# A change to a kernel

A Trainium2 kernel in raw Bass. Each change is traced through the code before it is run; then its result is given, and at the end why.

## The inputs

From the reference program:

~~~python
kernel_name = 'mk_gps_d2_gnn_r16_e1eab3'
~~~

The reference program's inputs, by name, type and shape:

~~~text
x: float32 [3125, 256]
src: int32 [50000]
dst: int32 [50000]
edge_weight: float32 [50000]
L0_gnn_W1: float32 [256, 256]
L0_gnn_b1: float32 [256]
L0_gnn_W2: float32 [256, 256]
L0_gnn_b2: float32 [256]
L0_mix_w_qkv: float32 [768, 256, 5]
L0_mix_bn_gamma: float32 [768]
L0_mix_bn_beta: float32 [768]
L0_mix_w_dw: float32 [768, 1, 5]
L0_mix_w_pw: float32 [768, 32, 1]
L0_mix_w_res: float32 [256, 512, 1]
L0_mix_b_res: float32 [256]
L0_ffn_Wr: float32 [256, 8]
L0_ffn_br: float32 [8]
L0_ffn_W1: float32 [8, 256, 512]
L0_ffn_b1: float32 [8, 512]
L0_ffn_W2: float32 [8, 512, 256]
L0_ffn_b2: float32 [8, 256]
L0_ffn_gamma: float32 [256]
L0_ffn_beta: float32 [256]
L1_gnn_W1: float32 [256, 1024]
L1_gnn_b1: float32 [1024]
L1_gnn_W2: float32 [1024, 256]
L1_gnn_b2: float32 [256]
L1_mix_kln_weight: float32 [8, 1, 32]
L1_mix_kln_bias: float32 [8, 1, 32]
L1_mix_vln_weight: float32 [8, 1, 32]
L1_mix_vln_bias: float32 [8, 1, 32]
L1_ffn_gate_w: float32 [256, 16]
L1_ffn_gate_b: float32 [16]
L1_ffn_w1: float32 [16, 256, 512]
L1_ffn_b1: float32 [16, 512]
L1_ffn_w2: float32 [16, 512, 256]
L1_ffn_b2: float32 [16, 256]
L1_ffn_gamma: float32 [256]
L1_ffn_beta: float32 [256]
~~~

## The kernel

This version passes the check below. Parts that the changes do not touch are left out, as marked.

~~~python
import math
from contextlib import ExitStack
import numpy as np
import concourse.bass as bass
from concourse import mybir
F32 = mybir.dt.float32
I32 = mybir.dt.int32
U32 = mybir.dt.uint32
BF16 = mybir.dt.bfloat16
ALU = mybir.AluOpType
ACT = mybir.ActivationFunctionType
AX = mybir.AxisListType
ds = bass.ds
P = 128
N = 3125
D = 256
KD = D // P
E = 50000
U = 5
T = -(-N // P)
NP = T * P
NI = T // U
TAIL = N - (T - 1) * P
assert T % U == 0
C = 4
GE = C * P
B = 4
G = -(-E // (GE * B)) * B
GB = G // B
W = 96
MAXR = -(-N // W)
NA = NP + P
BIG = 16384.0
CH = U * P
HALF = CH // 2
NCH = NP // CH
TD = 3 * D
KQ = TD // P
HID1 = 1024
# ... lines 40 to 48 stand in the diff
class Asked:
# ... lines 50 to 60 left out
class Chain:
    def __init__(self, engine, semaphore):
        self.engine, self.semaphore = engine, semaphore
        self.before, self.n, self.base = 0, 0, None
    def __call__(self, instruction):
        instruction.then_inc(self.semaphore, 1)
        self.n += 1
        at = self.before + self.n
        self.engine.wait_ge(self.semaphore, at if self.base is None else self.base + at)
    def enter(self, i, per):
        self.before, self.n, self.per, self.base = self.before + self.n, 0, per, i * per
    def leave(self, times):
        assert self.n == self.per, (self.n, self.per)
        self.before, self.n, self.base = self.before + self.per * times, 0, None
def kernel_body(nc, A, out):
    with ExitStack() as ctx:
        def sb(name, shape, dt=F32):
            return ctx.enter_context(nc.sbuf_tensor(name, shape, dt))
        semaphores = {}
        def S(name):
            if name not in semaphores:
# ... lines 82 to 89 stand in the diff
        ones = sb("ones", [P, P])
# ... lines 91 to 108 stand in the diff
        nm = sb("nm", [P, T])
# ... lines 110 to 119 stand in the diff
            for n in sizes:
                found.append(work[:, at:at + n])
                at += n
            assert at <= NWORK, at
# ... lines 124 to 130 stand in the diff
        srow = mflat[0:G, 0:GE].bitcast(I32)
        drow = mflat[0:G, GE:2 * GE].bitcast(I32)
        wrow = mflat[0:G, 2 * GE:3 * GE]
# ... lines 134 to 156 stand in the diff
        gb0 = v3(gb0_, D)
        wr = v3(f0r_[:, 0:KD * E0], E0)
        r0 = v3(f0r_[:, KD * E0:KD * E0 + 10 * E0], E0)
# ... lines 160 to 166 stand in the diff
        kv = v3(kvp_[:, 0:D], P)
        kt1, kt2 = v3(kvp_[:, D:2 * D], P), v3(kvp_[:, 2 * D:3 * D], P)
# ... lines 169 to 180 stand in the diff
            eng.wait_ge(S("stages"), 5 * k)
        def col(ap, t):
            return ap[:, ds(t, 1)]
        def tile_of(ap, t):
            return ap[:, ds(t, 1), :].rearrange("p a b -> p (a b)")
# ... lines 186 to 202 left out
        def root_of(fn, ap, scale=1.0):
# ... lines 204 to 241 left out
                        after(i, u, i * U + u)
# ... lines 243 to 249 stand in the diff
                    a, b = (rs, nm) if table is None else table
                    nc.scalar.activation(tile_of(MB, t), tile_of(X, t), ACT.Identity, bias=col(b, t),
                                         scale=col(a, t)).then_inc(S(s + "_mb"), 1)
# ... lines 253 to 265 left out
        def gather_pool(pool, s, dram, n0, b):
            for q in range(B):
# ... lines 268 to 271 left out
                nc.gpsimd.sem_inc(S("idxs_seen"), 1)
                for j in range(C):
                    nc.gpsimd.indirect_dma_start(
                        out=gath[:, q, j, :], out_offset=None, in_=dram,
                        in_offset=bass.IndirectOffsetOnAxis(ap=idxs[:, q, j:j + 1], axis=0),
# ... lines 277 to 292 left out
        def windows(s, g, h, weighted):
            for j in range(C):
                at = rel[:, ds(g, 1), j:j + 1].rearrange("p a c -> p (a c)")
# ... lines 296 to 354 left out
        def slot(u):
            return PS[:, u % 4, 0:D]
        def slot_free(t, u):
            return t + 1 + {0: 4, 4: 1}.get(u, 0)
        def bank(u):
            return PS[:, u, 0:D]
        def up_pe(pe, s, c, weights, rhs, at0, units):
            for m, w in enumerate(weights):
                for h in range(2):
                    n = m * 2 + h
                    pe.wait_ge(S(s + "_upfree"), at0 + n + 1)
                    for k in range(KD):
                        ins = nc.tensor.matmul(PS[:, 4 + n % 4, 0:HALF], w[k], rhs(k, c * CH + h * HALF),
                                               start=k == 0, stop=k == KD - 1)
                    ins.then_inc(S(s + "_up"), 1)
        def up_act(act, s, c, units, at0, func, bias, into):
            for m in range(units // 2):
                for h in range(2):
                    n = m * 2 + h
                    act.wait_ge(S(s + "_up"), at0 + n + 1)
# ... lines 375 to 396 stand in the diff
            def load(dst, src, name):
                sp.dma_start(dst, src).then_inc(S(name), 16)
            sp.wait_ge(S("padded"), 4)
# ... lines 400 to 408 left out
            sp.wait_ge(S("bd_zero"), 1)
# ... lines 410 to 413 left out
            load(bres_, A["b_res"].partition_broadcast(P), "w_mix")
# ... lines 415 to 420 stand in the diff
            load(brow_[0:1, 0:D], row(A["g0_b1"]), "w_g0")
# ... lines 422 to 427 left out
            sp.wait_ge(S("routed"), 1)
# ... lines 429 to 448 left out
            stage_end(sp, 7)
# ... lines 450 to 472 stand in the diff
            sp.wait_ge(S("out"), 16 * (NI + 1))
        @block.gpsimd
        def _(pool):
# ... lines 476 to 478 left out
            nc.gpsimd.memset(X[:, T - 1, :], 0.0).then_inc(S("padded"), 1)
            nc.gpsimd.memset(bd_, 0.0).then_inc(S("bd_zero"), 1)
            nc.gpsimd.memset(ident[:, :], 0.0).then_inc(S("pool_set"), 1)
            nc.gpsimd.memset(valid[:, :], 1.0).then_inc(S("pool_set"), 1)
            nc.gpsimd.memset(blockones[:, :], 0.0).then_inc(S("pool_set"), 1)
            pool.wait_ge(S("pool_set"), 3)
            nc.gpsimd.affine_select(out=ident[:, :], in_=ident[:, :], compare_op=ALU.not_equal, fill=1.0,
                                    base=0, pattern=[[-1, P]], channel_multiplier=1).then_inc(S("consts"), 1)
            nc.gpsimd.affine_select(out=valid[:, :], in_=valid[:, :], compare_op=ALU.is_ge, fill=0.0,
                                    base=N - 1, pattern=[[-P, T]], channel_multiplier=-1).then_inc(S("consts"), 1)
            for q in range(4):
                pool.wait_ge(S("consts"), q + 2)
                nc.gpsimd.memset(blockones[32 * q:32 * q + 32, 32 * q:32 * q + 32], 1.0).then_inc(S("consts"), 1)
            pool.wait_ge(S("consts"), 6)
            nc.gpsimd.memset(ones[:, :], 1.0).then_inc(S("consts"), 1)
            nc.gpsimd.memset(zeros[:, :], 0.0).then_inc(S("consts"), 1)
# ... lines 495 to 500 stand in the diff
            stage_end(pool, 1)
# ... lines 502 to 507 left out
            stage_end(pool, 6)
# ... lines 509 to 514 stand in the diff
            root_of(fn, rs[:, :])
# ... lines 516 to 520 left out
            ln_tiles_act(act, "l0", scaled=True)
            act.wait_ge(S("gram"), 1)
            nc.scalar.activation(gram, PS[:, 5:7, 0:D], ACT.Copy).then_inc(S("gram_sb"), 1)
# ... lines 524 to 554 left out
            nc.scalar.activation(sc[:, 2, :], sc[:, 1, :], ACT.Sqrt).then_inc(S("m0_n4"), 1)
# ... lines 556 to 562 stand in the diff
                    act.wait_ge(S("n0_mm"), t + 1)
                    nc.scalar.activation(stg[:, u, :, :], XNT[:, :, ds(t * P, P)], ACT.Copy)\
                        .then_inc(S("n0_stg"), 1)
# ... lines 566 to 572 stand in the diff
            root_of(fn, rs[:, :])
            ln_tiles_act(act, "f0")
# ... lines 575 to 578 left out
            nc.scalar.sem_inc(S("f0_upfree"), 4)
# ... lines 580 to 586 left out
            epilogue_act(act, "f0z")
# ... lines 588 to 594 stand in the diff
                act.wait_ge(S("m1_c"), t + 1)
                nc.scalar.activation(csq, zb, ACT.Square).then_inc(S("m1_sq"), 1)
# ... lines 597 to 600 left out
            nc.scalar.sem_inc(S("g1_upfree"), 4)
# ... lines 602 to 606 left out
            root_of(fn, rs[:, :])
# ... lines 608 to 627 stand in the diff
                    ins = nc.tensor.transpose(PS[:, q, j * P:j * P + G], rows[:, j * P:(j + 1) * P], ident[0:G, 0:G])
# ... lines 629 to 631 left out
            nc.tensor.transpose(PS[0:1, 3, P:P + G], gb2[:, 1:2], ident[0:G, 0:G]).then_inc(S("tab_t"), 1)
# ... lines 633 to 637 left out
            ln_tiles_pe(pe, "l0", scaled=True)
# ... lines 639 to 701 left out
            nc.tensor.sem_inc(S("n0_mm"), U)
            pe.wait_ge(S("w_g0"), 16 * 4)
            pe.wait_ge(S("n0_brow"), 1)
            with pe.Fori(0, NI) as i:
                for u in range(U):
# ... lines 707 to 713 stand in the diff
                        nc.tensor.matmul(bank(u), stg[:, u, k, :], w1t[:, k, :], start=False, stop=False)
# ... lines 715 to 718 left out
            ln_tiles_pe(pe, "f0")
# ... lines 720 to 744 left out
            ln_tiles_pe(pe, "l1")
# ... lines 746 to 769 left out
            with pe.Fori(0, NCH) as c:
# ... lines 771 to 773 left out
                for u in range(U):
                    pe.wait_ge(S("g1_dfree"), slot_free(c * U + u, u))
# ... lines 776 to 781 left out
                                               start=False, stop=k == 7)
# ... lines 783 to 789 stand in the diff
                for k in range(KD):
                    ins = nc.tensor.matmul(PS[:, u, D:D + E1], stg2[:, u, k, :], gate[:, k, :],
# ... lines 792 to 826 stand in the diff
            fn = Asked(v, S("asked"), S("answered"))
# ... lines 828 to 833 left out
            v.sem_inc(S("tab_rows"), 2)
            ch(nc.vector.tensor_reduce(out=gb2[:, 1:2], in_=mf, axis=AX.X, op=ALU.max))
# ... lines 836 to 842 stand in the diff
            ch(nc.vector.tensor_copy(base0[:, :], PS[0:1, 3, 0:G]))
# ... lines 844 to 862 left out
            ch(nc.vector.tensor_tensor(lo, lo, n2, ALU.mult))
# ... lines 864 to 870 stand in the diff
            nc.vector.tensor_scalar(sc[:, 7, 0:KD], PS[:, 7, 0:KD], 1.0 / N, None, ALU.mult).then_inc(S("gram_sb"), 1)
# ... lines 872 to 877 left out
            v.sem_inc(S("bn_zz"), 1)
# ... lines 879 to 961 left out
            with v.Fori(0, NI) as i:
# ... lines 963 to 968 left out
                for u in range(U):
# ... lines 970 to 973 left out
                    nc.vector.scalar_tensor_tensor(out=tile_of(MB, t), in0=tile_of(MB, t), scalar=0.2,
                                                   in1=tile_of(MB, t), op0=ALU.mult, op1=ALU.max).then_inc(S("n0_y"), 1)
# ... lines 976 to 984 left out
                ch(ins)
# ... lines 986 to 992 stand in the diff
            nc.vector.tensor_scalar(ysum, ysum, 1.0 / N, None, ALU.mult).then_inc(S("f0_ysum"), 1)
# ... lines 994 to 1024 left out
            v.sem_inc(S("f0_w2s"), 1)
            nc.vector.sem_inc(S("f0_dfree"), U)
            with v.Fori(0, NCH) as c:
                for u in range(U):
                    t = c * U + u
                    v.wait_ge(S("f0_dn"), t + 1 + U)
                    nc.vector.tensor_tensor(tile_of(MB, t), tile_of(MB, t), slot(u), ALU.add)\
# ... lines 1032 to 1038 stand in the diff
            nc.vector.tensor_scalar(rel[:, 0:G, :], rel0[:, :, :], 0.0, None, ALU.add)
# ... lines 1040 to 1049 left out
            ch(nc.vector.tensor_reduce(out=dinvc[:, :], in_=diag, axis=AX.X, op=ALU.add))
# ... lines 1051 to 1057 stand in the diff
            def mixer1_dve(t, q):
                z8 = v3(zb, HC)
                if q == 0:
# ... lines 1061 to 1066 left out
                    nc.vector.tensor_tensor(z8, z8, mean, ALU.subtract).then_inc(S("m1_c"), 1)
# ... lines 1068 to 1103 left out
            nc.vector.sem_inc(S("g1_dfree"), U)
            with v.Fori(0, NCH) as c:
                for u in range(U):
                    t = c * U + u
                    v.wait_ge(S("g1_dn"), t + 1)
                    nc.vector.tensor_copy(stg1[:, u, :, :], XNT[:, :, ds(t * P, P)]).then_inc(S("g1_stg"), 1)
                for u in range(U):
                    t = c * U + u
                    v.wait_ge(S("g1_dn"), t + 1 + U)
                    nc.vector.tensor_tensor(tile_of(X, t), tile_of(X, t), slot(u), ALU.add)\
# ... lines 1114 to 1120 stand in the diff
                nc.vector.tensor_copy(stg2[:, u, :, :], XNT[:, :, ds(t * P, P)]).then_inc(S("f1_stg"), 1)
                v.wait_ge(S("f1_gate"), t + 1 + U)
                nc.vector.tensor_copy(tile_of(lg, t), PS[:, u, D:D + E1]).then_inc(S("f1_lg"), 1)
            ln_tiles_dve(v, "f1", extra=gate_dve)
# ... lines 1125 to 1131 left out
            p1, p2, i1, i2 = (sc[:, k, :] for k in (2, 3, 4, 5))
            fn.ask(nc.vector.tensor_tensor(sc[:, 0, :], top[:, :, 1], top[:, :, 0], ALU.subtract))
            ch(nc.vector.tensor_scalar(p1, sc[:, 1, :], 1.0, None, ALU.add))
            ch(nc.vector.reciprocal(p1, p1))
# ... lines 1136 to 1179 stand in the diff
    from concourse.bass_utils import run_bass_kernel_spmd
# ... lines 1181 to 1183 left out
    def by_partition(v):
        return np.swapaxes(v.reshape(*v.shape[:-1], -1, P), -1, -2)
    laid = {
# ... lines 1187 to 1193 left out
        "f0_w2": a["L0_ffn_W2"], "f0_b2": a["L0_ffn_b2"], "f0_gamma": a["L0_ffn_gamma"], "f0_beta": a["L0_ffn_beta"],
# ... lines 1195 to 1201 stand in the diff
    nc = bacc.Bacc("TRN2", target_bir_lowering=False, num_devices=1)
# ... lines 1203 to 1208 left out
~~~

## The check

Each version is built for the chip and then run in the instruction-level simulator with its race detector on. The run must end, and the outputs must be finite and agree with the reference within bounds. A version can fail by a data race, a semaphore race, a deadlock, NaN or inf, wrong values, a read of memory that it has not written, or a refusal by the build. The simulator fills memory that was never written with NaN and refuses most reads of bytes that still belong to an earlier tile. The race detector takes semaphore waits and drains, with what follows from them, as order. Queue order serves between TensorE's matmuls and transposes, except in the row-tile case below; on another engine it does not order a compute instruction's write after an earlier compute instruction's read, whatever the distance. It also counts as data races, when nothing orders them, two engines on one PSUM bank and 32-partition quadrant, reads included; two matmuls from different row tiles of one tiling mode into one bank and quadrant; and two Pool instructions in which different Q7 cores both read or both write the same 16 partitions, the cores being counted from each operand's start partition. A wait on an engine's compute instruction covers its earlier compute instructions. Most reads of SBUF or PSUM bytes last written under another tensor's name are refused, padding included.

## Change 1, to the kernel above

~~~diff
--- before.py
+++ after.py
@@ -40,9 +40,13 @@
 F0, E0 = 512, 8
 F1, E1 = 512, 16
 TOPK = 2
+TILES1 = (TOPK * N + E1 * (P - 1)) // P
+PAIRS = -(-TILES1 // 2)
+SLOTS = 2 * PAIRS * P
 HC = 32
 HEADS = D // HC
 CAPACITY = float(math.ceil(N * 1.25 / E0))
+NORMS = ("l0", "f0", "f0z", "l1", "f1", "f1z")
 MAXNORM = float(np.float32(1.0 - 1e-5))
 ATANH_MAX = math.atanh(MAXNORM)
 TINY = 1e-30
@@ -82,8 +86,9 @@
                 semaphores[name] = ctx.enter_context(nc.semaphore(name))
             return semaphores[name]
         X = sb("X", [P, T, D])
-        XNT = sb("XNT", [P, KD, NP])
-        ACC = sb("ACC", [P, KD + 1, NA])
+        big = sb("big", [P, KD * NP + (KD + 1) * NA])
+        XNT = big[:, 0:KD * NP].rearrange("p (k n) -> p k n", k=KD)
+        ACC = big[:, KD * NP:KD * NP + (KD + 1) * NA].rearrange("p (k n) -> p k n", k=KD + 1)
         MB = sb("MB", [P, T, D])
         ident = sb("ident", [P, P])
         iota = sb("iota", [P, W])
@@ -91,18 +96,20 @@
         zeros = sb("zeros", [P, P])
         ones16 = sb("ones16", [P, P], BF16)
         blockones = sb("blockones", [P, P])
-        idx = sb("idx", [P, G, C], I32)
-        rel0 = sb("rel0", [P, G, C])
-        rel = sb("rel", [P, G + 1, C])
-        ewt = sb("ewt", [P, G + 1, C])
+        before = sb("before", [P, P])
+        pcol = sb("pcol", [P, 2])
+        tables = sb("tables", [P, 4, (G + 1) * C])
+        def table(k):
+            return tables[:, k, :].rearrange("p (g c) -> p g c", c=C)
+        idx = table(0)[:, 0:G, :].bitcast(I32)
+        rel0 = table(1)[:, 0:G, :]
+        rel = table(2)
+        ewt = table(3)
         base0 = sb("base0", [1, G], I32)
         base = sb("base", [1, G], I32)
         rounds = sb("rounds", [1, 1], I32)
         farthest = sb("farthest", [1, 1])
         idxs = sb("idxs", [P, B, C], I32)
-        gath = sb("gath", [P, B, C, D])
-        oh = sb("oh", [P, 2, C, W])
-        oh16 = sb("oh16", [P, 2, C, W], BF16)
         st = sb("st", [P, T, 6])
         mv = sb("mv", [P, T, 2])
         rs = sb("rs", [P, T])
@@ -110,10 +117,11 @@
         sc = sb("sc", [P, 8, T])
         valid = sb("valid", [P, T])
         dinvc = sb("dinvc", [P, T])
-        NWORK = 14720
+        NWORK = 20640
         work = sb("work", [P, NWORK])
         PS = ctx.enter_context(nc.psum_tensor("PS", [P, 8, 512], F32))
         xn_dram = nc.dram_tensor("xn_table", (NP, D), F32).ap()
+        xe_dram = nc.dram_tensor("expert_rows", (SLOTS + TOPK * P, D), F32).ap()
         xs_dram = nc.dram_tensor("xs_table", (NP, D), F32).ap()
         def areas(*sizes, start=0):
             at, found = start, []
@@ -124,7 +132,11 @@
             return found
         def v3(ap, b):
             return ap.rearrange("p (a b) -> p a b", b=b)
-        gflat = gath[:, :, :, :].rearrange("p s c d -> p (s c d)")
+        gflat, oh_, oh16_ = areas(B * C * D, 2 * C * W, C * W)
+        gath = gflat.rearrange("p (s c d) -> p s c d", s=B, c=C)
+        oh = oh_.rearrange("p (s c w) -> p s c w", s=2, c=C)
+        oh16 = oh16_.bitcast(BF16).rearrange("p (s c w) -> p s c w", s=2, c=C)
+        GATHER = B * C * D + 3 * C * W
         xb = v3(gflat[:, 0:U * D], D)
         hb = v3(gflat[:, U * D:2 * U * D], D)
         mflat = MB[:, :, :].rearrange("p t d -> p (t d)")
@@ -134,23 +146,23 @@
         sf, df, rf, mf = (mflat[0:G, k * GE:(k + 1) * GE] for k in range(3, 7))
         gb2 = mflat[0:G, 7 * GE:7 * GE + 4]
         H0T_, wc_, bd_, wres_, hh_, ks_, hsq_, ssq_, osq_, oo_, ff_, dw_, bn_, bres_ = areas(
-            KD * NP, KD * TD, KQ * P, 4 * D, 10 * P, 2 * P, KQ * P, KQ * P, 4 * P, 4 * P, 3 * P, KQ, 6 * KQ, D)
+            KD * NP, KD * TD, KQ * P, 4 * D, 10 * P, 2 * P, KQ * P, KQ * P, 4 * P, 4 * P, 3 * P, KQ, 6 * KQ, D, start=GATHER)
         H0T, wc, bd, wres = v3(H0T_, NP), v3(wc_, TD), v3(bd_, P), v3(wres_, D)
         hh = v3(hh_, P)
-        ks, hsq, ssq, osq, oo, ff, bn = (v3(a, P) for a in (ks_, hsq_, ssq_, osq_, oo_, ff_, bn_)) if False else (
+        ks, hsq, ssq, osq, oo, ff, bn = (
             v3(ks_, P), v3(hsq_, P), v3(ssq_, P), v3(osq_, P), v3(oo_, P), v3(ff_, P), v3(bn_, KQ))
         rr = v3(ssq_[:, 0:4 * P], P)
         bng, bnb, bns, bnt, bnu, bnm = (bn[:, i, :] for i in range(6))
         gram = v3(hh_[:, 0:KD * D], D)
-        zz, = areas(KD * TD, start=KD * NP + KD * TD + KQ * P + 4 * D + 10 * P)
+        zz, = areas(KD * TD, start=GATHER + KD * NP + KD * TD + KQ * P + 4 * D + 10 * P)
         zz = v3(zz, TD)
         msum = dw_[:, 0:0]
-        w1t_, w2t_, stg_, ust_, brow_ = areas(KD * D, KD * D, U * D, U * D, 3 * D)
+        w1t_, w2t_, stg_, ust_, brow_ = areas(KD * D, KD * D, U * D, U * D, 3 * D, start=GATHER)
         w1t, w2t = v3(w1t_, D), v3(w2t_, D)
         stg = stg_.rearrange("p (u k n) -> p u k n", u=U, k=KD)
         ust = ust_.rearrange("p (u k n) -> p u k n", u=U, k=KD)
         f0w1_, f0w2_, f0h_, f0b1_, f0row_, gb0_, f0r_ = areas(
-            TOPK * KD * F0, TOPK * 4 * D, TOPK * 4 * CH, TOPK * 4, 3 * D, 2 * D, 200)
+            TOPK * KD * F0, TOPK * 4 * D, TOPK * 4 * CH, TOPK * 4, 3 * D, 2 * D, 200, start=GATHER)
         f0w1 = f0w1_.rearrange("p (e k f) -> p e k f", e=TOPK, k=KD)
         f0w2 = f0w2_.rearrange("p (e k f) -> p e k f", e=TOPK, k=4)
         f0h = f0h_.rearrange("p (e k f) -> p e k f", e=TOPK, k=4)
@@ -160,7 +172,7 @@
         ysum = f0r_[:, 120:122]
         wexp = f0r_[:, 122:124]
         g1w1_, g1w2_, g1h_, g1b1_, g1row_, kvp_, vwb_, kwc_, z_, = areas(
-            KD * HID1, 8 * D, 8 * CH, 8, D, 4 * D, 2 * D, 8, 4 * D)
+            KD * HID1, 8 * D, 8 * CH, 8, D, 4 * D, 2 * D, 8, 4 * D, start=GATHER)
         g1w1, g1w2, g1h = v3(g1w1_, HID1), v3(g1w2_, D), v3(g1h_, CH)
         zb, csq = z_[:, 0:D], z_[:, D:2 * D]
         hst = v3(z_[:, 2 * D:2 * D + 4 * HEADS], HEADS)
@@ -169,12 +181,34 @@
         vwb, vbb = v3(vwb_[:, 0:D], P), v3(vwb_[:, D:2 * D], P)
         stg1 = gflat[:, 0:U * D].rearrange("p (u k n) -> p u k n", u=U, k=KD)
         stg2 = gflat[:, 2 * U * D:3 * U * D].rearrange("p (u k n) -> p u k n", u=U, k=KD)
-        e_w1_, e_w2_, e_h_, e_b1_, e_b2_, gb1_, gate_, grow_, lg_, wt_, top_, topi_ = areas(
-            2 * KD * F1, 2 * 4 * D, 4 * CH, 4 * E1, D, 2 * D, KD * E1, E1, T * E1, T * E1, T * 8, T * 8)
-        e_w1 = e_w1_.rearrange("p (s k f) -> p s k f", s=2, k=KD)
-        e_w2 = e_w2_.rearrange("p (s k f) -> p s k f", s=2, k=4)
-        e_h, gb1, gate = v3(e_h_, CH), v3(gb1_, D), v3(gate_, E1)
-        lg, wt, top, topi = v3(lg_, E1), v3(wt_, E1), v3(top_, 8), v3(topi_, 8).bitcast(U32)
+        e_w1 = big[:, 0:E1 * KD * F1].rearrange("p (e k f) -> p e k f", e=E1, k=KD)
+        e_w2_, = areas(E1 * 4 * D)
+        e_w2 = e_w2_.rearrange("p (e k f) -> p e k f", e=E1, k=4)
+        FREE1 = E1 * 4 * D
+        gate_, grow_ = areas(KD * E1, E1, start=GATHER)
+        gate = v3(gate_, E1)
+        lg_, o1_, o2_, cnt_, rk_, top_, topi_ = areas(*[T * E1] * 5, T * 8, T * 8, start=FREE1)
+        lg, o1, o2, cnt, rk = (v3(a, E1) for a in (lg_, o1_, o2_, cnt_, rk_))
+        top, topi = v3(top_, 8), v3(topi_, 8).bitcast(U32)
+        sct_, = areas(3 * D, start=FREE1 + 5 * T * E1 + 16 * T)
+        sct = v3(sct_, D)
+        NTILE = 2 * PAIRS
+        xs_, xt_, eh_, eht_, ys_, b3_, sel_, eji_, slots_ = areas(
+            2 * D, 2 * D, 2 * F1, 2 * F1, 2 * D, (F1 + D) // 2, P, NTILE, 2 * T, start=FREE1)
+        xs, xt, ys = v3(xs_, D), xt_.rearrange("p (s k n) -> p s k n", s=2, k=KD), v3(ys_, D)
+        eh, eht = v3(eh_, F1), eht_.rearrange("p (s k n) -> p s k n", s=2, k=4)
+        b3 = b3_.bitcast(BF16)
+        sel = v3(sel_.bitcast(BF16), P)
+        eji = eji_.bitcast(I32)
+        slots = v3(slots_.bitcast(I32), T)
+        wide = v3(eh_, E1)
+        nt_, ts_, te_ = (st[:, :, :].rearrange("p a b -> p (a b)")[:, k * E1:(k + 1) * E1] for k in range(3))
+        tflat = tables[:, :, :].rearrange("p a b -> p (a b)")
+        bf_, bg_ = (tflat[:, k * (F1 + D):(k + 1) * (F1 + D)] for k in range(2))
+        ej_ = tflat[:, 2 * (F1 + D):2 * (F1 + D) + NTILE]
+        cmb_, gb1_ = areas(U * TOPK * D, 2 * D)
+        cmb = cmb_.rearrange("p (u k d) -> p u k d", u=U, k=TOPK)
+        gb1 = v3(gb1_, D)
         block = ctx.enter_context(nc.Block())
         def stage_end(eng, k):
             eng.drain().then_inc(S("stages"), 1)
@@ -243,7 +277,7 @@
         def ln_tiles_act(act, s, table=None, scaled=False, free=None):
             nc.scalar.sem_inc(S(s + "_free"), U)
             if table is None:
-                act.wait_ge(S(s + "_nm"), 1)
+                act.wait_ge(S("norms"), NORMS.index(s) + 1)
             with act.Fori(0, NI) as i:
                 for u in range(U):
                     t = i * U + u
@@ -375,22 +409,23 @@
                     nc.scalar.activation(into(m)[:, h * HALF:(h + 1) * HALF], PS[:, 4 + n % 4, 0:HALF], func,
                                          bias=bias(m)).then_inc(S(s + "_upfree"), 1)
         def epilogue_act(act, s):
-            act.wait_ge(S(s + "_nm"), 1)
+            act.wait_ge(S("norms"), NORMS.index(s) + 1)
             with act.Fori(0, NI) as i:
                 for u in range(U):
                     t = i * U + u
                     nc.scalar.activation(tile_of(MB, t), tile_of(MB, t), ACT.Identity, bias=col(nm, t),
-                                         scale=col(rs, t)).then_inc(S(s + "_mbn"), 1)
+                                         scale=col(rs, t)).then_inc(S("mbn"), 1)
         def epilogue_dve(v, ch, s, gb):
             with v.Fori(0, NI) as i:
                 ch.enter(i, 3)
-                v.wait_ge(S(s + "_mbn"), i * U + U)
+                v.wait_ge(S("mbn"), i * U + U + (0 if s == "f0z" else T))
                 mb = MB[:, ds(i * U, U), :]
                 xx = X[:, ds(i * U, U), :]
                 ch(nc.vector.tensor_tensor(mb, mb, gb[:, 0:1, :].to_broadcast((P, U, D)), ALU.mult))
                 ch(nc.vector.tensor_tensor(mb, mb, gb[:, 1:2, :].to_broadcast((P, U, D)), ALU.add))
                 ch(nc.vector.tensor_tensor(xx, xx, mb, ALU.add))
-                v.sem_inc(S(s + "_x"), 1)
+                if s == "f1z":
+                    v.sem_inc(S("x_final"), 1)
             ch.leave(NI)
         @block.sync
         def _(sp):
@@ -415,6 +450,10 @@
             stage_end(sp, 1)
             table_store(sp, "l0", xn_dram)
             stage_end(sp, 2)
+            for h in range(KD):
+                sp.dma_start(xe_dram.rearrange("(t p) d -> p t d", p=P)[:, :, h * P:(h + 1) * P],
+                             zeros[:, :].rearrange("p (t d) -> p t d", t=1)
+                             .to_broadcast((P, SLOTS // P + TOPK, P))).then_inc(S("slots_zero"), 16)
             stage_end(sp, 3)
             load(w1t, A["g0_w1"].rearrange("(k p) o -> p k o", p=P), "w_g0")
             load(w2t, A["g0_w2"].rearrange("(k p) o -> p k o", p=P), "w_g0")
@@ -450,23 +489,24 @@
             stage_end(sp, 8)
             load(gate, A["f1_wg"].rearrange("(k p) e -> p k e", p=P), "w_gate")
             load(grow_[0:1, :], row(A["f1_bg"]), "w_gate")
-            load(e_b1_, A["f1_b1"], "w_f1")
-            load(e_b2_[0:E1, :], A["f1_b2"], "w_f1")
-            load(gb1[:, 0, :], A["f1_gamma"].partition_broadcast(P), "w_f1")
-            load(gb1[:, 1, :], A["f1_beta"].partition_broadcast(P), "w_f1")
-            with sp.Fori(0, E1 // 2) as i:
+            load(bf_[0:E1, 0:F1], A["f1_b1"], "w_gate")
+            load(bf_[0:E1, F1:F1 + D], A["f1_b2"], "w_gate")
+            stage_end(sp, 9)
+            load(e_w1, A["f1_w1"].rearrange("e (k p) f -> p e k f", p=P), "w_f1")
+            load(e_w2, A["f1_w2"].rearrange("e (k p) f -> p e k f", p=P), "w_f1")
+            sp.wait_ge(S("f1_scattered"), 1)
+            with sp.Fori(0, PAIRS + 1) as i:
                 for k in range(2):
-                    e = i * 2 + k
-                    sp.wait_ge(S("f1_wfree"), e + 1)
-                    load(e_w1[:, k, :, :], A["f1_w1"].rearrange("e (k p) f -> e p k f", p=P)[ds(e, 1), :, :, :]
-                         .rearrange("a p k f -> (a p) k f"), f"f1_w{k}")
-                    load(e_w2[:, k, :, :], A["f1_w2"].rearrange("e (k p) f -> e p k f", p=P)[ds(e, 1), :, :, :]
-                         .rearrange("a p k f -> (a p) k f"), f"f1_w{k}")
+                    sp.wait_ge(S("f1_tx"), i * 2 + k + 1)
+                    sp.dma_start(xs[:, k, :], xe_dram[ds((i * 2 + k) * P, P), :]).then_inc(S(f"f1_xs{k}"), 16)
+            stage_end(sp, 10)
+            load(gb1[:, 0, :], A["f1_gamma"].partition_broadcast(P), "w_f1n")
+            load(gb1[:, 1, :], A["f1_beta"].partition_broadcast(P), "w_f1n")
             with sp.Fori(0, NI - 1) as i:
-                sp.wait_ge(S("f1z_x"), i + 1)
+                sp.wait_ge(S("x_final"), i + 1)
                 sp.dma_start(out[0:(T - U) * P, :].rearrange("(t p) d -> p t d", p=P)[:, ds(i * U, U), :],
                              X[:, ds(i * U, U), :]).then_inc(S("out"), 16)
-            sp.wait_ge(S("f1z_x"), NI)
+            sp.wait_ge(S("x_final"), NI)
             sp.dma_start(out[(T - U) * P:(T - 1) * P, :].rearrange("(t p) d -> p t d", p=P),
                          X[:, T - U:T - 1, :]).then_inc(S("out"), 16)
             sp.dma_start(out[(T - 1) * P:N, :], X[0:TAIL, T - 1, :]).then_inc(S("out"), 16)
@@ -495,6 +535,12 @@
             nc.gpsimd.memset(ones16[:, :], 1.0).then_inc(S("consts"), 1)
             nc.gpsimd.iota(iota[:, :], pattern=[[1, W]], base=0, channel_multiplier=0,
                            allow_small_or_imprecise_dtypes=True).then_inc(S("consts"), 1)
+            nc.gpsimd.iota(pcol[:, 0:1], pattern=[[0, 1]], base=0, channel_multiplier=1,
+                           allow_small_or_imprecise_dtypes=True).then_inc(S("consts"), 1)
+            nc.gpsimd.memset(before[:, :], 1.0).then_inc(S("consts"), 1)
+            pool.wait_ge(S("consts"), 12)
+            nc.gpsimd.affine_select(out=before[:, :], in_=before[:, :], compare_op=ALU.is_ge, fill=0.0,
+                                    base=-1, pattern=[[1, P]], channel_multiplier=-1).then_inc(S("consts"), 1)
             nc.gpsimd.memset(rel[:, :, :], -1.0).then_inc(S("consts"), 1)
             nc.gpsimd.memset(ewt[:, :, :], 0.0).then_inc(S("consts"), 1)
             nc.gpsimd.memset(ACC[:, :, :], 0.0).then_inc(S("consts"), 1)
@@ -509,6 +555,45 @@
             gather_pool_all(pool, "g1", xs_dram)
             stage_end(pool, 7)
             stage_end(pool, 8)
+            stage_end(pool, 9)
+            pool.wait_ge(S("slots_zero"), 16 * KD)
+            with pool.Fori(0, T) as t:
+                for k in range(TOPK):
+                    pool.wait_ge(S("f1_sct"), t * TOPK + k + 1)
+                    nc.gpsimd.tensor_copy(idxs[:, k, 0:1], slots[:, k, ds(t, 1)]).then_inc(S("f1_idxs"), 1)
+                    pool.wait_ge(S("f1_idxs"), t * TOPK + k + 1)
+                    pool.sem_inc(S("idxs_seen"), 1)
+                    nc.gpsimd.indirect_dma_start(
+                        out=xe_dram, out_offset=bass.IndirectOffsetOnAxis(ap=idxs[:, k, 0:1], axis=0),
+                        in_=sct[:, k, :], in_offset=None).then_inc(S(f"f1_put{k}"), 16)
+                    pool.wait_ge(S(f"f1_put{k}"), t * 16 + 16)
+                    pool.sem_inc(S("f1_sct_free"), 1)
+            nc.gpsimd.sem_inc(S("f1_scattered"), 1)
+            nc.gpsimd.sem_inc(S("f1_ys_free"), 2)
+            with pool.Fori(0, PAIRS) as i:
+                for k in range(2):
+                    pool.wait_ge(S("f1_ys"), i * 2 + k + 1)
+                    pool.sem_inc(S("idxs_seen"), 1)
+                    nc.gpsimd.dma_start(xe_dram[ds((i * 2 + k) * P, P), :], ys[:, k, :]).then_inc(S(f"f1_out{k}"), 16)
+                for k in range(2):
+                    pool.wait_ge(S(f"f1_out{k}"), i * 16 + 16)
+                    pool.sem_inc(S("f1_ys_free"), 1)
+            stage_end(pool, 10)
+            for k in range(2):
+                pool.wait_ge(S(f"f1_out{k}"), PAIRS * 16)
+            with pool.Fori(0, NI) as i:
+                for u in range(U):
+                    t = i * U + u
+                    pool.wait_ge(S("f1_cmb"), t + 1)
+                    nc.gpsimd.tensor_copy(idxs[:, 0, 0:TOPK], slots[:, :, ds(t, 1)].rearrange("p k a -> p (k a)"))\
+                        .then_inc(S("f1_idxs"), 1)
+                    pool.wait_ge(S("f1_idxs"), TOPK * T + t + 1)
+                    pool.sem_inc(S("idxs_seen"), 1)
+                    for k in range(TOPK):
+                        nc.gpsimd.indirect_dma_start(
+                            out=cmb[:, u, k, :], out_offset=None, in_=xe_dram,
+                            in_offset=bass.IndirectOffsetOnAxis(ap=idxs[:, 0, k:k + 1], axis=0),
+                        ).then_inc(S(f"f1_got{u}"), 16)
         @block.scalar
         def _(act):
             fn = Asked(act, S("asked"), S("answered"))
@@ -556,7 +641,6 @@
             act.wait_ge(S("m0_n4"), 1)
             fn.give(nc.scalar.activation(sc[:, 3, :], sc[:, 2, :], ACT.Tanh))
             act.wait_ge(S("m0_done"), 1)
-            nc.scalar.sem_inc(S("n0_ps_free"), U)
             with act.Fori(0, NI) as i:
                 for u in range(U):
                     t = i * U + u
@@ -566,7 +650,7 @@
                 for u in range(U):
                     t = i * U + u
                     act.wait_ge(S("n0_y"), t + 1)
-                    nc.scalar.activation(brow_[:, 0:D] if False else hb[:, u, :], tile_of(MB, t), ACT.Square,
+                    nc.scalar.activation(hb[:, u, :], tile_of(MB, t), ACT.Square,
                                          accum_out=col(sc[:, 1, :], t)).then_inc(S("n0_ss"), 1)
             root_of(fn, sc[:, 1, :])
             stage_end(act, 4)
@@ -588,7 +672,7 @@
             stage_end(act, 5)
             root_of(fn, ACC[:, KD, 0:NP])
             root_of(fn, rs[:, :])
-            act.wait_ge(S("l1_tab"), 1)
+            act.wait_ge(S("norms"), NORMS.index("l1") + 1)
             ln_tiles_act(act, "l1", table=(sc[:, 0, :], sc[:, 1, :]))
             stage_end(act, 6)
             with act.Fori(0, T) as t:
@@ -608,20 +692,30 @@
             ln_tiles_act(act, "f1")
             fn.take()
             fn.give(nc.scalar.activation(sc[:, 1, :], sc[:, 0, :], ACT.Exp))
-            act.wait_ge(S("w_f1"), 16 * 4)
-            nc.scalar.sem_inc(S("f1_upfree"), 4)
-            with act.Fori(0, E1 // 2) as i:
+            stage_end(act, 9)
+            with act.Fori(0, T) as t:
+                for k in range(TOPK):
+                    act.wait_ge(S("f1_sct_free"), t * TOPK + k + 1)
+                    nc.scalar.activation(sct[:, k, :], tile_of(MB, t), ACT.Copy).then_inc(S("f1_sct"), 1)
+            act.wait_ge(S("f1_scattered"), 1)
+            def copy_xt(n, k):
+                act.wait_ge(S("f1_tx"), n + 1 + 2)
+                nc.scalar.activation(xt[:, k, :, :], v3(PS[:, k, 0:D], P), ACT.Copy).then_inc(S("f1_xt"), 1)
+            for k in range(2):
+                copy_xt(k, k)
+            with act.Fori(0, PAIRS) as i:
                 for k in range(2):
-                    with act.Fori(0, NCH) as c:
-                        n = (i * 2 + k) * NCH + c
-                        act.wait_ge(S("f1_dn"), n * U + U)
-                        up_act(act, "f1", c, 8, n * 8, ACT.Relu,
-                               lambda m: e_b1_[:, ds((i * 2 + k) * 4 + m, 1)], lambda m: e_h[:, m, :])
+                    act.wait_ge(S("f1_h"), i * 2 + k + 1)
+                    act.wait_ge(S("f1_th"), i * 2 + k + 1)
+                    nc.scalar.activation(eh[:, k, :], PS[:, 2 + k, :], ACT.Relu).then_inc(S("f1_eh"), 1)
+                for k in range(2):
+                    copy_xt(i * 2 + 2 + k, k)
+            stage_end(act, 10)
             root_of(fn, rs[:, :])
             epilogue_act(act, "f1z")
         @block.tensor
         def _(pe):
-            pe.wait_ge(S("consts"), 13)
+            pe.wait_ge(S("consts"), 16)
             for q, rows in enumerate((sf, rf, wrow)):
                 pe.wait_ge(S("tab_rows"), q + 1)
                 for j in range(C):
@@ -707,7 +801,6 @@
                     t = i * U + u
                     pe.wait_ge(S("n0_stg"), t + 1)
                     pe.wait_ge(S("n0_u"), t + 1)
-                    pe.wait_ge(S("n0_y"), t + 1 - U) if False else None
                     pe.wait_ge(S("n0_ps"), t + 1)
                     nc.tensor.matmul(bank(u), ones[0:1, :], brow_[0:1, 2 * D:3 * D], start=True, stop=False)
                     for k in range(KD):
@@ -783,7 +876,7 @@
                     ins.then_inc(S("g1_dn"), 1)
             stage_end(pe, 8)
             nc.tensor.sem_inc(S("f1_gate"), U)
-            pe.wait_ge(S("w_gate"), 32)
+            pe.wait_ge(S("w_gate"), 64)
             def gate_pe(i, u, t):
                 pe.wait_ge(S("f1_stg"), t + 1)
                 ins = nc.tensor.matmul(PS[:, u, D:D + E1], ones[0:1, :], grow_[0:1, :], start=True, stop=False)
@@ -792,35 +885,54 @@
                                            start=False, stop=k == KD - 1)
                 ins.then_inc(S("f1_gate"), 1)
             ln_tiles_pe(pe, "f1", after=gate_pe)
-            nc.tensor.sem_inc(S("f1_b"), U)
-            pe.wait_ge(S("f1_wt"), 1)
-            pe.wait_ge(S("w_f1"), 64)
-            with pe.Fori(0, NI) as i:
-                for u in range(U):
-                    pe.wait_ge(S("f1_wts"), i * U + u + 1)
-                    nc.tensor.transpose(PS[0:E1, 6, 0:P], hb[:, u, 0:E1], ident[:, :]).then_inc(S("f1_wT"), 1)
-                    pe.wait_ge(S("f1_wTs"), i * U + u + 1)
-                    pe.wait_ge(S("f1_b0"), i * U + u + 1)
-                    nc.tensor.matmul(bank(u), stg2[0:E1, u, 0, :], e_b2_[0:E1, :], start=True, stop=True)\
-                        .then_inc(S("f1_b"), 1)
-            pe.wait_ge(S("f1_b0"), T + U)
-            nc.tensor.sem_inc(S("f1_dn"), U)
-            nc.tensor.sem_inc(S("f1_wfree"), 2)
-            with pe.Fori(0, E1 // 2) as i:
-                for s in range(2):
-                    pe.wait_ge(S(f"f1_w{s}"), i * 32 + 32)
-                    with pe.Fori(0, NCH) as c:
-                        n = (i * 2 + s) * NCH + c
-                        up_pe(pe, "f1", c, [[e_w1[:, s, k, m * P:(m + 1) * P] for k in range(KD)] for m in range(4)],
-                              lambda k, at: XNT[:, k, ds(at, HALF)], n * 8, 8)
-                        pe.wait_ge(S("f1_upfree"), n * 8 + 8 + 4)
-                        for u in range(U):
-                            pe.wait_ge(S("f1_dfree"), slot_free(n * U + u, u))
-                            for k in range(4):
-                                ins = nc.tensor.matmul(slot(u), e_h[:, k, u * P:(u + 1) * P], e_w2[:, s, k, :],
-                                                       start=k == 0, stop=k == 3)
-                            ins.then_inc(S("f1_dn"), 1)
-                    pe.drain().then_inc(S("f1_wfree"), 1)
+            pe.wait_ge(S("f1_cnt"), 1)
+            nc.tensor.matmul(PS[:, 5, 0:T * E1], before[:, :], cnt_, start=True, stop=True)
+            nc.tensor.matmul(PS[:, 6, 0:T * E1], ones[:, :], cnt_, start=True, stop=True).then_inc(S("f1_rank"), 1)
+            stage_end(pe, 9)
+            pe.wait_ge(S("w_f1"), 32)
+            pe.wait_ge(S("f1_b3"), 1)
+            def transpose_x(n, k):
+                pe.wait_ge(S(f"f1_xs{k}"), 16 + (n - k) * 8)
+                for m in range(KD):
+                    ins = nc.tensor.transpose(PS[:, k, m * P:(m + 1) * P], xs[:, k, m * P:(m + 1) * P], ident[:, :])
+                ins.then_inc(S("f1_tx"), 1)
+            nc.tensor.sem_inc(S("f1_tx"), 2)
+            nc.tensor.sem_inc(S("f1_th"), 2)
+            nc.tensor.sem_inc(S("f1_y"), 2)
+            for k in range(2):
+                transpose_x(k, k)
+            with pe.Fori(0, PAIRS) as i:
+                for k in range(2):
+                    n = i * 2 + k
+                    pe.wait_ge(S("f1_xt"), n + 1)
+                    pe.wait_ge(S("f1_sel"), n + 1)
+                    e = pe.value_load(eji[0:1, ds(n, 1)], min_val=0, max_val=E1 - 1)
+                    nc.tensor.matmul(PS[:, 2 + k, :], sel[0:96, k, :], b3[0:96, 0:F1], start=True, stop=False)
+                    for m in range(KD):
+                        ins = nc.tensor.matmul(PS[:, 2 + k, :], xt[:, k, m, :],
+                                               e_w1[:, ds(e, 1), m, :].rearrange("p a f -> p (a f)"),
+                                               start=False, stop=m == KD - 1)
+                    ins.then_inc(S("f1_h"), 1)
+                for k in range(2):
+                    n = i * 2 + k
+                    pe.wait_ge(S("f1_eh"), n + 1)
+                    for m in range(4):
+                        ins = nc.tensor.transpose(PS[:, 4 + k, m * P:(m + 1) * P], eh[:, k, m * P:(m + 1) * P], ident[:, :])
+                    ins.then_inc(S("f1_th"), 1)
+                    if k == 0:
+                        for q in range(2):
+                            transpose_x(i * 2 + 2 + q, q)
+                for k in range(2):
+                    n = i * 2 + k
+                    e = pe.value_load(eji[0:1, ds(n, 1)], min_val=0, max_val=E1 - 1)
+                    pe.wait_ge(S("f1_ht"), n + 1)
+                    nc.tensor.matmul(PS[:, 6 + k, 0:D], sel[0:96, k, :], b3[0:96, F1:F1 + D], start=True, stop=False)
+                    for m in range(4):
+                        ins = nc.tensor.matmul(PS[:, 6 + k, 0:D], eht[:, k, m, :],
+                                               e_w2[:, ds(e, 1), m, :].rearrange("p a f -> p (a f)"),
+                                               start=False, stop=m == 3)
+                    ins.then_inc(S("f1_y"), 1)
+            stage_end(pe, 10)
         @block.vector
         def _(v):
             ch = Chain(v, S("dve"))
@@ -836,7 +948,7 @@
             ch(nc.vector.tensor_scalar(gb2[:, 0:1], gb2[:, 0:1], float(N), None, ALU.min))
             v.sem_inc(S("tab_rows"), 1)
             v.wait_ge(S("tab_t"), 4)
-            v.wait_ge(S("consts"), 13)
+            v.wait_ge(S("consts"), 16)
             for q, table in enumerate((idx[:, :, :], rel0[:, :, :], ewt[:, 0:G, :])):
                 ch(nc.vector.tensor_copy(table.rearrange("p g c -> p c g"), v3(PS[:, q, :], P)[:, :, 0:G]))
             ch(nc.vector.tensor_copy(rel[:, 0:G, :], rel0[:, :, :]))
@@ -864,7 +976,7 @@
             ch(nc.vector.scalar_tensor_tensor(out=lo, in0=lo, scalar=1.0, in1=fac, op0=ALU.add, op1=ALU.subtract))
             ch(nc.vector.scalar_tensor_tensor(out=lo, in0=n, scalar=0.05, in1=lo, op0=ALU.is_lt, op1=ALU.mult))
             ch(nc.vector.tensor_tensor(fac, fac, lo, ALU.add))
-            v.sem_inc(S("l0_nm"), 1)
+            v.sem_inc(S("norms"), 1)
             stage_end(v, 1)
             ln_tiles_dve(v, "l0", scaled=fac)
             v.wait_ge(S("gram"), 1)
@@ -986,7 +1098,7 @@
             ch.leave(NI)
             stage_end(v, 4)
             ln_stats(v, ch, fn, X, 1e-5)
-            v.sem_inc(S("f0_nm"), 1)
+            v.sem_inc(S("norms"), 1)
             ln_tiles_dve(v, "f0")
             v.wait_ge(S("f0_free"), T + U)
             ch(nc.vector.tensor_reduce(out=ysum, in_=XNT[:, :, 0:N], axis=AX.X, op=ALU.add))
@@ -1032,7 +1144,7 @@
                         .then_inc(S("f0_dfree"), 1)
             v.wait_ge(S("f0_dfree"), T + U)
             ln_stats(v, ch, fn, MB, 1e-5)
-            v.sem_inc(S("f0z_nm"), 1)
+            v.sem_inc(S("norms"), 1)
             v.wait_ge(S("w_f0n"), 32)
             epilogue_dve(v, ch, "f0z", gb0)
             stage_end(v, 5)
@@ -1051,7 +1163,7 @@
             ln_stats(v, ch, fn, X, 1e-5)
             ch(nc.vector.tensor_tensor(sc[:, 0, :], rs[:, :], dinvc[:, :], ALU.mult))
             ch(nc.vector.tensor_tensor(sc[:, 1, :], nm[:, :], dinvc[:, :], ALU.mult))
-            v.sem_inc(S("l1_tab"), 1)
+            v.sem_inc(S("norms"), 1)
             ln_tiles_dve(v, "l1")
             stage_end(v, 6)
             c1 = Chain(v, S("dve_mix1"))
@@ -1114,7 +1226,7 @@
                         .then_inc(S("g1_dfree"), 1)
             stage_end(v, 8)
             ln_stats(v, ch, fn, X, 1e-5)
-            v.sem_inc(S("f1_nm"), 1)
+            v.sem_inc(S("norms"), 1)
             def gate_dve(i, u, t):
                 v.wait_ge(S("f1_free"), t + 1 + U)
                 v.wait_ge(S("f1_gate"), t + 1)
@@ -1136,44 +1248,93 @@
             ch(nc.vector.tensor_tensor(p2, p1, sc[:, 1, :], ALU.mult))
             ch(nc.vector.tensor_copy(i1, topi[:, :, 0]))
             ch(nc.vector.tensor_copy(i2, topi[:, :, 1]))
-            def over_experts(ap):
+            def by_node(ap):
                 return ap.rearrange("p (t a) -> p t a", a=1).to_broadcast((P, T, E1))
-            io = iota[:, 0:E1].rearrange("p (a e) -> p a e", a=1).to_broadcast((P, T, E1))
-            ch(nc.vector.tensor_tensor(wt, io, over_experts(i1), ALU.is_equal))
-            ch(nc.vector.tensor_tensor(wt, wt, over_experts(p1), ALU.mult))
-            ch(nc.vector.tensor_tensor(lg, io, over_experts(i2), ALU.is_equal))
-            ch(nc.vector.tensor_tensor(lg, lg, over_experts(p2), ALU.mult))
-            ch(nc.vector.tensor_tensor(wt, wt, lg, ALU.add))
-            v.sem_inc(S("f1_wt"), 1)
-            nc.vector.sem_inc(S("f1_b0"), U)
+            def by_expert(ap, n=T):
+                return ap.rearrange("p (a e) -> p a e", a=1).to_broadcast((P, n, E1))
+            for o, i_k in ((o1, i1), (o2, i2)):
+                ch(nc.vector.tensor_tensor(o, by_expert(iota[:, 0:E1]), by_node(i_k), ALU.is_equal))
+                ch(nc.vector.tensor_tensor(o, o, by_node(valid[:, :]), ALU.mult))
+            nc.vector.tensor_tensor(cnt_, o1_, o2_, ALU.add).then_inc(S("f1_cnt"), 1)
+            v.wait_ge(S("f1_rank"), 1)
+            ch(nc.vector.tensor_copy(rk_, PS[:, 5, 0:T * E1]))
+            ch(nc.vector.tensor_copy(cnt_, PS[:, 6, 0:T * E1]))
+            for e in range(E1):
+                ins = nc.vector.tensor_tensor_scan(out=lg[:, :, e], data0=ones[:, 0:T], data1=cnt[:, :, e],
+                                                   initial=0.0, op0=ALU.mult, op1=ALU.add)
+            ch(ins)
+            ch(nc.vector.tensor_scalar(eji_[:, 0:E1].bitcast(I32), lg[:, T - 1, :], 1.0 / P, 0.498, ALU.mult, ALU.add))
+            ch(nc.vector.tensor_copy(nt_, eji_[:, 0:E1].bitcast(I32)))
+            ch(nc.vector.tensor_tensor_scan(out=te_, data0=ones[:, 0:E1], data1=nt_, initial=0.0,
+                                            op0=ALU.mult, op1=ALU.add))
+            ch(nc.vector.tensor_tensor(ts_, te_, nt_, ALU.subtract))
+            ch(nc.vector.tensor_scalar(ts_, ts_, float(P), None, ALU.mult))
+            ch(nc.vector.tensor_tensor(rk_, rk_, lg_, ALU.add))
+            ch(nc.vector.tensor_tensor(rk_, rk_, cnt_, ALU.subtract))
+            ch(nc.vector.tensor_tensor(rk, rk, by_expert(ts_), ALU.add))
+            for k, o in enumerate((o1, o2)):
+                slot_f = sc[:, 4 + k, :]
+                ch(nc.vector.tensor_tensor(o, o, rk, ALU.mult))
+                ch(nc.vector.tensor_reduce(out=slot_f, in_=o, axis=AX.X, op=ALU.add))
+                ch(nc.vector.tensor_scalar(sc[:, 6, :], valid[:, :], -1.0, 1.0, ALU.mult, ALU.add))
+                ch(nc.vector.tensor_scalar(sc[:, 7, 0:1], pcol[:, 0:1], float(SLOTS + k * P), None, ALU.add))
+                ch(nc.vector.scalar_tensor_tensor(out=slot_f, in0=sc[:, 6, :], scalar=sc[:, 7, 0:1], in1=slot_f,
+                                                  op0=ALU.mult, op1=ALU.add))
+            v.wait_ge(S("w_gate"), 64)
+            stage_end(v, 9)
+            for k in range(TOPK):
+                ch(nc.vector.tensor_copy(slots[:, k, :], sc[:, 4 + k, :]))
+            v.sem_inc(S("f1_sct_free"), 2)
+            jj = iota[:, 0:NTILE].rearrange("p (j a) -> p j a", a=1).to_broadcast((P, NTILE, E1))
+            ch(nc.vector.tensor_tensor(wide, by_expert(te_, NTILE), jj, ALU.is_le))
+            ch(nc.vector.tensor_reduce(out=ej_[:, 0:NTILE], in_=wide, axis=AX.X, op=ALU.add))
+            ch(nc.vector.tensor_scalar(ej_[:, 0:NTILE], ej_[:, 0:NTILE], float(E1 - 1), None, ALU.min))
+            ch(nc.vector.tensor_copy(eji[:, 0:NTILE], ej_[:, 0:NTILE]))
+            ch(nc.vector.memset(b3[0:96, :], 0.0))
+            for k in range(3):
+                ch(nc.vector.tensor_copy(b3[32 * k:32 * k + E1, :], bf_[0:E1, :]))
+                if k < 2:
+                    ch(nc.vector.tensor_copy(bg_[0:E1, :], b3[32 * k:32 * k + E1, :]))
+                    ch(nc.vector.tensor_tensor(bf_[0:E1, :], bf_[0:E1, :], bg_[0:E1, :], ALU.subtract))
+            ch(nc.vector.tensor_scalar(pcol[:, 1:2], pcol[:, 0:1], 32.0, -32.0, ALU.is_ge, ALU.mult))
+            ch(nc.vector.tensor_tensor(sc[:, 7, 0:1], pcol[:, 0:1], pcol[:, 1:2], ALU.add))
+            ch(nc.vector.tensor_scalar(pcol[:, 1:2], pcol[:, 0:1], 64.0, -32.0, ALU.is_ge, ALU.mult))
+            ch(nc.vector.tensor_tensor(pcol[:, 1:2], pcol[:, 1:2], sc[:, 7, 0:1], ALU.add))
+            v.sem_inc(S("f1_b3"), 1)
+            v.wait_ge(S("f1_scattered"), 1)
+            with v.Fori(0, PAIRS) as i:
+                for k in range(2):
+                    n = i * 2 + k
+                    v.wait_ge(S("f1_y"), n + 1)
+                    nc.vector.tensor_scalar(sel[0:96, k, :], ej_[0:96, ds(n, 1)].to_broadcast((96, P)),
+                                            pcol[0:96, 1:2], None, ALU.is_equal).then_inc(S("f1_sel"), 1)
+                for k in range(2):
+                    n = i * 2 + k
+                    v.wait_ge(S("f1_th"), n + 1 + 2)
+                    nc.vector.tensor_copy(eht[:, k, :, :], v3(PS[:, 4 + k, :], P)).then_inc(S("f1_ht"), 1)
+                for k in range(2):
+                    n = i * 2 + k
+                    v.wait_ge(S("f1_y"), n + 1 + 2)
+                    v.wait_ge(S("f1_ys_free"), n + 1)
+                    nc.vector.tensor_copy(ys[:, k, :], PS[:, 6 + k, 0:D]).then_inc(S("f1_ys"), 1)
+            stage_end(v, 10)
+            nc.vector.sem_inc(S("f1_cmb"), U)
             with v.Fori(0, NI) as i:
-                for u in range(U):
-                    t = i * U + u
-                    v.wait_ge(S("f1_b"), t + 1)
-                    nc.vector.tensor_copy(hb[:, u, 0:E1], tile_of(wt, t)).then_inc(S("f1_wts"), 1)
-                    v.wait_ge(S("f1_wT"), t + 1)
-                    nc.vector.tensor_copy(stg2[0:E1, u, 0, :], PS[0:E1, 6, 0:P]).then_inc(S("f1_wTs"), 1)
-                for u in range(U):
-                    t = i * U + u
-                    v.wait_ge(S("f1_b"), t + 1 + U)
-                    nc.vector.tensor_tensor(tile_of(MB, t), tile_of(MB, t), bank(u), ALU.add).then_inc(S("f1_b0"), 1)
-            v.wait_ge(S("f1_b0"), T + U)
-            nc.vector.sem_inc(S("f1_dfree"), U)
-            with v.Fori(0, E1 // 2) as i:
-                for s in range(2):
-                    with v.Fori(0, NCH) as c:
-                        for u in range(U):
-                            t = c * U + u
-                            n = (i * 2 + s) * T + t
-                            v.wait_ge(S("f1_dn"), n + 1 + U)
-                            nc.vector.scalar_tensor_tensor(
-                                out=tile_of(MB, t), in0=slot(u),
-                                scalar=wt[:, ds(t, 1), ds(i * 2 + s, 1)].rearrange("p a b -> p (a b)"),
-                                in1=tile_of(MB, t), op0=ALU.mult, op1=ALU.add).then_inc(S("f1_dfree"), 1)
-            v.wait_ge(S("f1_dfree"), E1 * T + U)
+                for k in range(TOPK):
+                    for u in range(U):
+                        t = i * U + u
+                        if k == 0:
+                            v.wait_ge(S(f"f1_got{u}"), i * 32 + 32)
+                        ins = nc.vector.scalar_tensor_tensor(out=tile_of(MB, t), in0=cmb[:, u, k, :],
+                                                             scalar=col((p1, p2)[k], t), in1=tile_of(MB, t),
+                                                             op0=ALU.mult, op1=ALU.add)
+                        ins.then_inc(S("f1_cmb" if k else "f1_cmb0"), 1)
+                    if k == 0:
+                        v.wait_ge(S("f1_cmb0"), i * U + U)
+            v.wait_ge(S("f1_cmb"), T + U)
             ln_stats(v, ch, fn, MB, 1e-5)
-            v.sem_inc(S("f1z_nm"), 1)
-            v.wait_ge(S("w_f1"), 64)
+            v.sem_inc(S("norms"), 1)
+            v.wait_ge(S("w_f1n"), 32)
             epilogue_dve(v, ch, "f1z", gb1)
 def kernel(**inputs):
     import concourse.bacc as bacc
@@ -1195,7 +1356,7 @@
         "g1_w1": a["L1_gnn_W1"], "g1_b1": by_partition(a["L1_gnn_b1"]), "g1_w2": a["L1_gnn_W2"], "g1_b2": a["L1_gnn_b2"],
         "m1_kw": by_partition(a["L1_mix_kln_weight"].reshape(-1)), "m1_kb": by_partition(a["L1_mix_kln_bias"].reshape(-1)),
         "m1_vw": a["L1_mix_vln_weight"].reshape(-1), "m1_vb": a["L1_mix_vln_bias"].reshape(-1),
-        "f1_wg": a["L1_ffn_gate_w"], "f1_bg": a["L1_ffn_gate_b"], "f1_w1": a["L1_ffn_w1"], "f1_b1": by_partition(a["L1_ffn_b1"].reshape(-1)),
+        "f1_wg": a["L1_ffn_gate_w"], "f1_bg": a["L1_ffn_gate_b"], "f1_w1": a["L1_ffn_w1"], "f1_b1": a["L1_ffn_b1"],
         "f1_w2": a["L1_ffn_w2"], "f1_b2": a["L1_ffn_b2"], "f1_gamma": a["L1_ffn_gamma"], "f1_beta": a["L1_ffn_beta"],
     }
     laid = {k: np.ascontiguousarray(v) for k, v in laid.items()}
~~~

### Trace

1. The diff, in order.
 - Constants: TILES1 = 8282 // 128 = 64, PAIRS = 32, SLOTS = 8192, NORMS.
 - Buffers: XNT and ACC become views of `big`. idx, rel0, rel and ewt become views of `tables`. gath, oh and oh16 move into `work`, which grows to 20640 floats. `before`, `pcol` and `xe_dram` [8448, 256] are new.
 - Layer-1 expert views are re-cut, with all experts resident.
 - Semaphores: the `_nm` names and `l1_tab` become `norms`, `_mbn` becomes `mbn`, `_x` becomes `x_final`.
 - SP: zero fill of xe_dram, weight loads, xs loads, gb1 loads.
 - Pool: new constants, scatter, row stores, combine gathers through `idxs`.
 - ACT, PE and DVE: routing, 64 expert tiles in banks 0 to 7, weighted combine. Stages 9 and 10 are added.

2. Space. `big` is 6400 + 9984 = 16384 floats = 65536 B, and e_w1 needs 16·2·512 = 16384, an exact fit. `work` is 82560 B, X and MB 25600 B each. The constant tensors (ident, iota, ones, zeros, ones16, blockones, before, pcol) take 3208 B, tables 6464, base0 and base 800, and the remaining small tensors 2072. The sum is 25600 + 65536 + 25600 + 82560 + 3208 + 6464 + 800 + 2072 = 211840 B. The Trainium skill (SBUF) gives about 208 KiB usable, 212992 B. Rounding small tensors to 32 B adds about 256 B, so it fits. Inside `work`, the mixer-0 areas end at 5248 + 14506 = 19754, and the last expert area ends at 16384 + 4210 = 20594. Both are under 20640.

3. Constants. Before the new wait the `consts` increments are 2 + 4 + 2 + 1 + 1 + 2 = 12, matching `wait_ge(S("consts"), 12)`. The affine_select, rel, ewt and ACC then make 16, matching both changed waits. The select keeps f - p - 1 >= 0, so `before` as lhsT gives an exclusive rank over partitions.

4. `norms`: only DVE increments it, in the order l0, f0, f0z, l1, f1, f1z, and ACT waits for 1 to 6. `mbn` gets 25 per epilogue, and the second adds T = 25. Both close.

5. Routing. PE writes banks 5 and 6 after `f1_cnt`, and DVE reads them after `f1_rank`. cnt_ is overwritten only after that same wait. `ch(ins)` on the sixteenth scan covers the earlier fifteen. The tile count is count/128 + 0.498 written as int32. With rounding to nearest, 1 gives 1, 128 gives 1 and 129 gives 2, a ceiling. The Trainium skill does not state the rounding of this conversion. The rank is partition-exclusive plus tile-inclusive minus the tile's count. Invalid nodes go to 8192 + k·128 + p, at most 8447, inside 8448 rows.

6. Scatter aliasing. sct is work[18784:19552]; DVE's `wide` is 17408 to 18432, b3 starts at 19968, and eji and slots start at 20480. These are disjoint from sct. eht and ys overlap it, but DVE writes them after `f1_scattered`. The zero fill is closed by `slots_zero` 32.

7. Scatter counts. DVE adds 2 to `f1_sct_free` once slots is complete. ACT's wait for (t, k) is 2t + k + 1. At t = 1, k = 0 it is 3, so one Pool increment is needed, which follows `f1_put0` >= 16. DVE's increment precedes any Pool increment through ACT's first wait. Here `idxs[:, k, 0:1]` is rewritten only after `pool.wait_ge(S(f"f1_put{k}"), t * 16 + 16)`, so the DMA that used those offsets has finished. Middle t = 12, k = 1: 26 = 2 + 24. Last t = 24, k = 1: 50. Closed.

8. Expert loop, i = 0. `f1_tx` is preset to 2; xs 0 and 1 load, transpose and raise it to 4. ACT's copy_xt(0) waits 3 and copy_xt(1) waits 4. h(n) waits `f1_xt` and `f1_sel`. The eh transposes go to banks 4 and 5, and x(2), x(3) go to banks 0 and 1, whose readers were covered by `f1_xt` 1 and 2. y(n) waits `f1_ht`.
 - i = 15: SP loads xs 30 after `f1_tx` 31, that is 29 transposes including x(28).
 - i = 31: x(64) and x(65) read rows up to 8447, and SP's 33rd trip supplies them. Counts match.

9. Could bank 6 + k be overwritten while DVE still reads y(n-2)? y(n) waits `f1_ht` n + 1, and that DVE copy comes after the ys(n-2) copy; a wait on an engine's compute instruction covers its earlier compute instructions. eht is rewritten after th(n), which follows y(n-2) on PE. sel is rewritten after y(n-2) by `f1_y` n + 1. ys(n) waits `f1_ys_free` n + 1, which includes the store of n-2. All close.

10. Operands. sel and b3 are bf16 on 96 partitions. The three bias copies sit at partitions 0, 32 and 64, and pcol column 1 becomes p mod 32 there. The subtraction has both inputs at partition 0. eji is complete before `f1_b3`, so value_load reads written bytes in 0 to 15. The row stores to xe_dram come after their own xs reads through the whole chain.

11. Combine buffers. Stage 10 ends all use of e_w2, then cmb takes work[0:2560] and gb1 the next 512. cmb slot u is reused at t + 5 after `f1_cmb` t + 6, meaning t's second add is done. `f1_got{u}` gets 32 per trip. At i = 4 DVE waits 160. Closed for cmb.

12. Are the offsets protected in the same loop? Pool runs
`nc.gpsimd.tensor_copy(idxs[:, 0, 0:TOPK], slots[...])`, waits `f1_idxs` at 50 + t + 1, then issues two gathers with `ap=idxs[:, 0, k:k + 1]`.
The buffer is always `idxs[:, 0, 0:2]`: no index by u or t.
 - t = 0: `f1_cmb` is preset to 5, the wait for 1 passes, the copy makes `f1_idxs` 51, and two gathers read idxs and raise `f1_got0` later.
 - t = 1: `wait_ge(S("f1_cmb"), 2)` passes on the preset, and the copy rewrites the same bytes. No wait on `f1_got0` stands between.
 - t = 12: the wait is for 13 = 5 + 8, so gathers up to t = 7 are done; those of t = 11 are not covered.
 - t = 24: the wait is for 25, covering up to t = 19.

13. Does anything else order that write after the read? `f1_idxs` marks the copy, before the gathers; `idxs_seen` is incremented before the gathers too. The only completion signal of the gathers is `f1_got{u}`, waited on by DVE and returned through `f1_cmb` five tiles late. Pool queue order remains, and under the check it does not order a compute instruction's write after an earlier read on Pool. The Trainium skill (DMA) gives the completion semaphore as the order an author has. The scatter in step 7 does wait; this loop does not. The suspicion stands: a write of idxs for t + 1 unordered with the offset read of t.

14. The hidden gather_pool lines do not bear on this, since the whole new loop is printed. The output tail uses `x_final` 1 to 4 and then 5, which closes.

15. Weighing. Routing, tile pipeline and space close. The one fault is the single offset row in the combine loop, met at t = 1 on every run because the preset 5 leaves no wait. The forecast is a data race on `idxs`. The remaining doubt is whether the detector counts the offset read as finished when Pool issues the gather.

Verdict before the run: it fails with a data race (chance of passing: 30 in 100).

### Result

The version failed with a data race.

~~~text
RaceCondition: Single-core race (core 0)
WRITE(idxs) without proper synchronization with prior op READ(idxs) that updates f1_got0 to 16, but this WRITE only waited on f1_got0 >= 0.
Prior Instruction I-924 :  PL DMACopy out=[dt.float32@work_set:[[20640, 128], [1, 256]]] in=[dt.float32@expert_rows_set:[[256, 8448], [1, 256]], dt.int32@idxs_set:[[16, 128], [1, 1]], R[Pool_last_index_922]] queue=qPoolDynamic mode=Copy oob_is_err=True cce_op=AluOpType.bypass single_packet=False ant_dge_precooked=False  update:S[f1_got0]+=16
Current Instruction I-931 :  PL TensorCopy out=[dt.int32@idxs_set:[[16, 128], [1, 2]]] in=[dt.int32@work_set:R[Pool_tmp_936][[20640, 128], [25, 2]]]  update:S[f1_idxs]++1
~~~

## Trying a fix

Steps 12 and 13 found it. I-931 is the next tile's `tensor_copy` into `idxs[:, 0, 0:TOPK]`; I-924 is a tile 0 gather, raising `f1_got0` to 16. Five separate `idxs` pairs give each copy the five-tile distance that `f1_cmb` already protects.

~~~diff
--- before.py
+++ after.py
@@ -586,5 +586,6 @@
                     t = i * U + u
                     pool.wait_ge(S("f1_cmb"), t + 1)
-                    nc.gpsimd.tensor_copy(idxs[:, 0, 0:TOPK], slots[:, :, ds(t, 1)].rearrange("p k a -> p (k a)"))\
+                    nc.gpsimd.tensor_copy(idxs[:, u // 2, (u % 2) * TOPK:(u % 2 + 1) * TOPK],
+                                          slots[:, :, ds(t, 1)].rearrange("p k a -> p (k a)"))\
                         .then_inc(S("f1_idxs"), 1)
                     pool.wait_ge(S("f1_idxs"), TOPK * T + t + 1)
@@ -593,5 +594,6 @@
                         nc.gpsimd.indirect_dma_start(
                             out=cmb[:, u, k, :], out_offset=None, in_=xe_dram,
-                            in_offset=bass.IndirectOffsetOnAxis(ap=idxs[:, 0, k:k + 1], axis=0),
+                            in_offset=bass.IndirectOffsetOnAxis(
+                                ap=idxs[:, u // 2, (u % 2) * TOPK + k:(u % 2) * TOPK + k + 1], axis=0),
                         ).then_inc(S(f"f1_got{u}"), 16)
         @block.scalar
~~~

The five pairs use 10 of the 16 columns of `idxs`, so space and counts stay. A pair is rewritten at t + 5 after `f1_cmb` t + 6, which follows the DVE wait on both gathers of t through `f1_got{u}`. The scatter's reads ended at `f1_put{k}`. The remaining risk is a fault in the tail or in the values that this race hid. Chance of passing: 80 in 100.

The patched version passed the check.

The pass confirms that five offset pairs, each rewritten five tiles later, remove the race on `idxs`; the patched version was not run on a chip. The patch cures the fault. It adds no wait and leaves every count and the size of `idxs` alone, so tiles of the combine loop may still overlap and no part of the change is given up. The scatter needs no such mending: it already waits on `f1_put{k}`.

## Why change 1 failed

The deciding rule is the check's: queue order on Pool does not order a compute instruction's write after an earlier read, so rewritten offsets need a wait that follows the completion of the DMA that reads them, or an explicit drain on Pool. Before the change these lines did not exist: the experts' weighted sum took `wt` on DVE, with no gather and no offsets.

For a chip, the Trainium skill (DMA, GPSIMD) says that a pair of Q7 cores generates the descriptors and that consecutive Pool instructions are no barrier between cores, so an overwrite is possible; whether harm follows is unsettled.

The trace in hindsight. The forecast before the first run was right, and by the real cause; steps 12 and 13 decided it. Step 6 is false in "eji and slots start at 20480": eji starts there, slots at 20544; the disjointness holds. Step 12 understates t = 12: DVE awaits all five `f1_got{u}` of a trip before its first `f1_cmb` add, so the gathers up to t = 9 are done; those of t = 11 remain uncovered. Step 5 left the int32 rounding unproved. The first result settles step 15's doubt: the detector does not take the offset read as finished at issue. The patched version passed, so the check found no second fault behind the race.

To carry over. When a loop issues indirect DMAs whose offsets sit in a small staging buffer, check that the rewrite comes after a wait that follows the completion of the DMA that reads it, or after an explicit drain on Pool. Where the only such wait is on a credit preset to several tiles, as many sets of offsets meet the rule; a single set needs a wait of its own on that completion, or an explicit drain on Pool.
